# A change to a kernel

A Trainium2 kernel in raw Bass. Each change is traced through the code before it is run; then its result is given, and at the end why.

## The inputs

The reference program's inputs, by name, type and shape:

~~~text
L0_attn_x: float32 [8, 256, 128]
L0_attn_Wq: float32 [128, 128]
L0_attn_Wk: float32 [128, 128]
L0_attn_Wv: float32 [128, 128]
L0_attn_Wo: float32 [128, 128]
L0_attn_lq1: float32 [8]
L0_attn_lk1: float32 [8]
L0_attn_lq2: float32 [8]
L0_attn_lk2: float32 [8]
L0_ffn_Wr: float32 [128, 8]
L0_ffn_br: float32 [8]
L0_ffn_W1: float32 [8, 128, 512]
L0_ffn_b1: float32 [8, 512]
L0_ffn_g1: float32 [8, 512]
L0_ffn_be1: float32 [8, 512]
L0_ffn_W2: float32 [8, 512, 128]
L0_ffn_b2: float32 [8, 128]
L0_ffn_g2: float32 [8, 128]
L0_ffn_be2: float32 [8, 128]
~~~

## The kernel

This version passes the check below. Parts that the changes do not touch are left out, as marked.

~~~python
from contextlib import ExitStack
import math
import concourse.bass as bass
from concourse import mybir
F32 = mybir.dt.float32
BF16 = mybir.dt.bfloat16
I32 = mybir.dt.int32
U32 = mybir.dt.uint32
ALU = mybir.AluOpType
ACT = mybir.ActivationFunctionType
X = mybir.AxisListType.X
P = 128
BATCH, SEQ, DIM = 8, 256, 128
TOK = BATCH * SEQ
TT = TOK // P
NE, TOPK, FF = 8, 2, 512
FC = FF // P
SLOT_TILES = TOPK * TOK // P + NE - 1
PAIRS = (SLOT_TILES + 1) // 2
# ... lines 20 to 22 left out
VD = DIM // HEADS
SLOTS, MAXSLOT = 8, 6
LAMBDA_INIT = 0.8 - 0.6 * math.exp(-0.3 * 6)
GUARD = 2.0 ** 60
A_STEPS, B_STEPS, D_STEPS = 8, 3, 5
PACK = 8
YBASE = TOPK * TT
YRING = 4
# ... lines 31 to 38 stand in the diff
class Steps:
    def __init__(self, eng, sem, n=0):
        self.eng, self.sem, self.n = eng, sem, n
    def __call__(self, ins):
        self.begin(ins)
        self.settle()
    def begin(self, ins):
        ins.then_inc(self.sem, 1)
# ... lines 47 to 58 left out
def build(nc, x, Wq, Wk, Wv, Wo, lq1, lk1, lq2, lk2, Wr, br, W1, b1, g1, be1, W2, b2, g2, be2, out, stages=("f1", "at", "f2")):
    with ExitStack() as ctx:
# ... lines 61 to 64 left out
        banks = ctx.enter_context(nc.psum_tensor("bank", [P, 8, 512], F32))
        bank = [banks[:, i, :] for i in range(8)]
# ... lines 67 to 103 left out
        ones16 = sb("ones16", [P, P], BF16)
        before = sb("before", [P, P], BF16)
# ... lines 106 to 148 left out
        eid = sb("eid", [1, 40], I32)
# ... lines 150 to 156 left out
        picks = rank[:].rearrange("p a b -> p (a b)").bitcast(BF16)[:, 0:3 * NE * (BATCH + 1)].rearrange("p (n s e) -> p n s e", s=3, e=NE)
# ... lines 158 to 247 left out
        common = ("mv sd xn xnTp xnTc lgp top gexp picked rankp slot eid "
                  "xg0 xg1 xg2 xg3 xTp xTc h relu bn mv1 sq1 hTp hTc A ya mv2 sq2 yz yf yst0 yst1 "
                  "dest yld0 yld1 pcomb comb lstep gsum gTp gTc be2 be2a")
# ... lines 251 to 258 left out
        def first_row(t, k):
            u = TOPK * t + k
            return sems["f1"][f"xg{u}"], 16 * len(range(u, SLOT_TILES, 4)) + 16
# ... lines 262 to 264 left out
        def moe_sync(sp, S, first):
# ... lines 266 to 268 left out
            if first:
                for p in range(PAIRS):
                    k = min(2, SLOT_TILES - 2 * p)
# ... lines 272 to 277 left out
            for d in range(BATCH - 2):
# ... lines 279 to 281 left out
            sp.wait_ge(S["yst0"], 16 * PAIRS)
            sp.wait_ge(S["yst1"], 16 * (SLOT_TILES - PAIRS))
# ... lines 284 to 292 left out
        def load_tiles(sp, S, q):
            a, b = TABLES[q], TABLES[q + 1]
            where = lambda n: sp.value_load(addr[0:1, n:n + 1], min_val=0, max_val=(NE * TT + NE - 2) * P)
            sp.wait_ge(S["slot"], q + 1)
            first = [where(n) for n in range(a, a + 4)]
            sp.wait_ge(*scattered(q))
            for n in range(a, b):
                p = n // 2
                v = first[n - a] if n < a + 4 else where(n)
                if p >= 2:
# ... lines 303 to 309 stand in the diff
        def empty_rows(sp, S, e):
            sp.wait_ge(S["base"], 2)
            n = TT if e < NE else NE - 1
            sp.dma_start(xr_dram[e * TOK:e * TOK + n * P, :].rearrange("(p c) w -> p (c w)", p=P), row_buf[1][:, 0:n * ROW]
                         ).then_inc(sems["f1"]["xnst"], 16)
        def second_copies(sp, S, d):
            sp.wait_ge(S["xn"], 2 * d + 2)
            sp.wait_ge(sems["f1"]["xnst"], EMPTIED + 16 * d)
# ... lines 318 to 322 left out
        def scatter(pool, S, t):
# ... lines 324 to 329 left out
            for k in range(TOPK):
# ... lines 331 to 333 left out
                pool.indirect_dma_start(out=xr_dram, out_offset=bass.IndirectOffsetOnAxis(ap=slot2[:, c:c + 1], axis=0),
                                        in_=rows_of[t // HALF][:, t % HALF, k, :], in_offset=None
                                        ).then_inc(scattered(sum(t >= n for n in SCATTERED_BY[1:]))[0], 16)
        def moe_gpsimd(pool, S, first):
            if not first:
                tiles = [range(min(2, SLOT_TILES - 2 * p)) for p in range(PAIRS)]
                def numbers(p):
                    for j in tiles[p]:
                        pool.wait_ge(S[f"xg{2 * (p % 2) + j}"], 16 * (p // 2 + 1))
                    for j in tiles[p]:
                        n = 2 * p + j
                        last = pool.tensor_scalar(dest_u[:, n:n + 1], xgw[:, n % 4, DIM:ROW], spare[:, n:n + 1], None, ALU.min)
                    last.then_inc(S["dest"], 1)
                def outgoing(p):
                    pool.wait_ge(S["dest"], p + 1)
                    pool.wait_ge(S["yf"], p + 1)
                    for j in tiles[p]:
                        pool.indirect_dma_start(out=y_dram, out_offset=bass.IndirectOffsetOnAxis(ap=dest_u[:, 2 * p + j:2 * p + j + 1], axis=0),
                                                in_=yo[:, p % 2, j, :], in_offset=None).then_inc(S[f"yst{p % 2}"], 16)
                pool.wait_ge(S["base"], 3)
                numbers(0)
                numbers(1)
                scatter(pool, S, 12)
                scatter(pool, S, 13)
# ... lines 358 to 367 stand in the diff
                    if p == 4:
                        pool.wait_ge(S["top"], 1)
                        pool.tensor_tensor(gden[:], euler[:], mw[:], ALU.pow).then_inc(S["gexp"], 1)
                return
            pool.wait_ge(S["xnst"], 16)
            pool.wait_ge(S["slot"], 1)
            def gather(n, u):
# ... lines 375 to 377 left out
            tiles = [range(min(2, SLOT_TILES - 2 * p)) for p in range(PAIRS)]
# ... lines 379 to 391 left out
            for p in range(PAIRS - 4):
# ... lines 393 to 396 left out
            pool.tensor_scalar(picks[:, 0, 0, :], lo_iota[:, 0:NE], float(TT), None, ALU.mult).then_inc(F["base"], 1)
# ... lines 398 to 413 left out
            act.wait_ge(S["xnTp"], g + 1)
            if g == 3:
                act.wait_ge(S["lgp"], 1)
            act.copy(turned_slot(g), turn_bank(g)[:].rearrange("p (a b) -> p a b", a=4)).then_inc(S["xnTc"], 1)
        def routing_banks(d):
            rows_at, small = {BATCH - 2: (7, 0), BATCH - 1: (1, 0)}.get(d, (0, 1))
            small = bank[small]
# ... lines 421 to 427 stand in the diff
                act.wait_ge(S["lgp"], d - 1)
            act.copy(xnT[:, d % 2, 0:2, :], routing_banks(d)[0].rearrange("p (a b) -> p a b", a=2)).then_inc(S["xnTc"], 1)
        def turn_batch(pe, S, d):
            pe.wait_ge(S["xn"], 2 * d + 2)
            for j in range(2):
                t = 2 * d + j
                last = pe.transpose(routing_banks(d)[0][:, j * P:(j + 1) * P], rows_of[t // HALF][:, t % HALF, 0, 0:DIM], ident[:])
            last.then_inc(S["xnTp"], 1)
        def batch_logits(pe, S, d):
# ... lines 437 to 439 left out
            o = routing_banks(d)[1]
            pe.matmul(o.rearrange("p (a e) -> p a e", a=2), ones16[0:3, :], picked[0:3, 3:4, :].to_broadcast([3, 2, NE]), start=True, stop=False)
            for j in range(2):
                last = pe.matmul(o[:, j * NE:(j + 1) * NE], xnT[:, d % 2, j, :], wrs[:], start=False, stop=(j == 1))
            last.then_inc(S["lgp"], 1)
        def batch_ranks(pe, S, d):
            pe.wait_ge(S["picked"], d + 1)
            o = routing_banks(d)[2]
# ... lines 448 to 456 stand in the diff
            o = routing_banks(d)[1]
            for j in range(2):
                step.begin(dve.max(best8[:, 2 * d + j, :], o[:, j * NE:(j + 1) * NE]))
        def batch_places(dve, S, step, d):
            o = routing_banks(d)[1]
            step.settle()
            for j in range(2):
                step.begin(dve.max_index(place8[:, 2 * d + j, :], best8[:, 2 * d + j, :], o[:, j * NE:(j + 1) * NE]))
        def batch_marks(dve, S, step, d):
            step.settle()
            if d == 0:
                dve.wait_ge(S["base"], 5)
            t2 = slice(2 * d, 2 * d + 2)
            shape = [P, TOPK, 2, NE]
            step(dve.tensor_tensor(oh[:, :, t2, :], place8[:, t2, 0:TOPK].rearrange("p t k -> p k t")[:, :, :, None].to_broadcast(shape),
                                   lo_iota[:, None, None, 0:NE].to_broadcast(shape), ALU.is_equal))
            dve.tensor_tensor(picks[:, d, 1:3, :], oh[:, 0, t2, :], oh[:, 1, t2, :], ALU.add).then_inc(S["picked"], 1)
            dve.wait_ge(S["picked"], d + 1)
            if d == BATCH - 1:
                dve.wait_ge(S["base"], 7)
            with nc.allow_low_precision(reason="whole numbers up to 128 are exact in bf16"):
                total = dve.tensor_reduce(picks[:, d + 1, 0, :], picks[:, d].rearrange("p s e -> p e s"), X, ALU.add)
            if d < BATCH - 2:
                step(total)
            else:
                total.then_inc(S["base"], 1)
        def batch_slots(dve, S, step, d):
            dve.wait_ge(S["rankp"], d + 1)
            t2 = slice(2 * d, 2 * d + 2)
            if d in COUNTED:
                step.begin(dve.tensor_scalar(ntile_i[0:1], count_bank(COUNTED.index(d))[0:1], float(P - 1) if d == BATCH - 1 else 0.0, None, ALU.add))
            dve.tensor_tensor(gmix[:, :, t2, :], oh[:, :, t2, :],
                              routing_banks(d)[2].rearrange("p (a e) -> p a e", a=2)[:, None].to_broadcast([P, TOPK, 2, NE]),
                              ALU.mult).then_inc(S["pos"], 1)
            dve.wait_ge(S["pos"], 2 * d + 1)
            with nc.allow_low_precision(reason="one whole number and zeros"):
                dve.tensor_reduce(slot2[:].rearrange("p (k t) -> p k t", k=TOPK)[:, :, t2], gmix[:, :, t2, :], X, ALU.add).then_inc(S["pos"], 1)
# ... lines 494 to 510 left out
        def deviations(act, S, g, n=2):
# ... lines 512 to 516 left out
        def scalar_pair(act, S, first):
            x_at, h_at = pair_banks(S)
            def copy_xT(m, u, k=2):
                act.wait_ge(S["xTp"], m + 1)
                if not (isinstance(m, int) and m < 2):
                    act.wait_ge(S["h"], m - 1)
                act.activation(xT[:, u, 0:k, :], x_at[:, 0:k * P].rearrange("p (j e) -> p j e", j=k), ACT.Copy, bias=1.0).then_inc(S["xTc"], 1)
            def relu(m, u, k=2):
                act.wait_ge(S["h"], m + 1)
                if not (isinstance(m, int) and m < 2):
                    act.wait_ge(S["hTp"], m - 1)
                    act.wait_ge(S["bn"], m - 1)
                act.activation(hh[:, u, 0:k, :], banks[:, h_at[u]:h_at[u] + k, :], ACT.Relu).then_inc(S["relu"], 1)
            def copy_hT(n, u, k=2):
                act.wait_ge(S["hTp"], n + 1)
                if not (isinstance(n, int) and n < 2):
                    act.wait_ge(S["A"], n - 1)
                act.copy(hT[:, u, 0:k, :], banks[:, 5:5 + k, :]).then_inc(S["hTc"], 1)
            def sqrt1(m, u, k=2):
                act.wait_ge(S["mv1"], m + 1)
                act.activation(sd1[:, u, 0:k], mv1[:, u, 0:k, 1], ACT.Sqrt, bias=eps_c[:]).then_inc(S["sq1"], 1)
            def sqrt2(m, u, k=2):
                act.wait_ge(S["mv2"], m + 1)
                act.activation(sd2[:, u, 0:k], mv2[:, u, 0:k, 1], ACT.Sqrt, bias=eps_c[:]).then_inc(S["sq2"], 1)
            def finish(m, u, k=2):
                act.wait_ge(S["yz"], m + 1)
                if not (isinstance(m, int) and m < 2):
                    act.wait_ge(S[f"yst{u}"], (m - u) * (8 if first else 16))
                for j in range(k):
                    last = act.activation(yo[:, u, j, :], yz[:, u, j, :], ACT.Copy, scale=r2[:, u, j:j + 1])
                last.then_inc(S["yf"], 1)
            return copy_xT, relu, copy_hT, sqrt1, sqrt2, finish
        def moe_scalar(act, S, first):
# ... lines 550 to 581 left out
            def gates_turned():
                act.wait_ge(S["gTp"], 1)
                act.copy(gsT[:], gates_bank(first)).then_inc(S["gTc"], 1)
            if first:
                gates_turned()
            copy_xT, relu, copy_hT, sqrt1, sqrt2, finish = scalar_pair(act, S, first)
            def body(n, u, kx=2, kh=2, k=2, lag=True):
                copy_hT(n, u, k)
                if kx:
                    copy_xT(n + 2, u, kx)
                sqrt1(n, u, k)
                if lag:
                    sqrt2(n - 1, 1 - u)
                if kh:
                    relu(n + 1, 1 - u, kh)
                if lag:
                    finish(n - 1, 1 - u)
            if first:
                copy_xT(0, 0)
# ... lines 601 to 605 left out
                relu(0, 0)
                own_b2(1)
                copy_xT(1, 1)
                own_bias(act, 0, 4)
                body(0, 0, lag=False)
                own_bias(act, 4, 10)
                body(1, 1)
                own_bias(act, 10, 16)
# ... lines 614 to 624 stand in the diff
                gate_diagonals(act, (4, 5, 12, 13))
        def turn_rows(pe, S, g, first):
            pe.wait_ge(S["xn"], 4 * g + 4)
            for j in range(4):
                last = pe.transpose(turn_bank(g)[:, j * P:(j + 1) * P], xn[:, 4 * g + j, :], ident[:])
            last.then_inc(S["xnTp"], 1)
        def logits(pe, S, g, first):
            pe.wait_ge(S["xnTc"], g + 1)
# ... lines 633 to 636 left out
        def tensor_pair(pe, S):
            x_at, h_at = pair_banks(S)
            def turn_x(m, i, u, k=2):
                if not (isinstance(m, int) and m == 0):
                    pe.wait_ge(S["xTc"], m)
                for j in range(k):
                    pe.wait_ge(S[f"xg{2 * u + j}"], i * 16 + 16)
                    last = pe.transpose(x_at[:, j * P:j * P + P], xg[:, 2 * u + j, :], ident[:])
                last.then_inc(S["xTp"], 1)
            def hidden(m, u, es):
                pe.wait_ge(S["xTc"], m + 1)
                if h_at[0] == h_at[1]:
                    if not (isinstance(m, int) and m == 0):
                        pe.wait_ge(S["relu"], m)
                elif not (isinstance(m, int) and m < 2):
                    pe.wait_ge(S["relu"], m - 1)
                for j, e in enumerate(es):
                    last = pe.matmul(bank[h_at[u] + j][:], xT[:, u, j, :], w1s[:, bass.ds(e * FF, FF)], start=True, stop=True)
                last.then_inc(S["h"], 1)
            def turn_h(n, u, k=2):
                pe.wait_ge(S["relu"], n + 1)
                if not (isinstance(n, int) and n == 0):
                    pe.wait_ge(S["hTc"], n)
                for j in range(k):
                    for c in range(FC):
                        last = pe.transpose(bank[5 + j][:, c * P:c * P + P], hh[:, u, j, c * P:(c + 1) * P], ident[:])
                last.then_inc(S["hTp"], 1)
            def second(n, u, es):
                pe.wait_ge(S["hTc"], n + 1)
                if not (isinstance(n, int) and n < 1):
                    pe.wait_ge(S["ya"], n)
                for j, e in enumerate(es):
                    for c in range(FC):
                        last = pe.matmul(bank[7][:, j * DIM:(j + 1) * DIM], hT[:, u, j, c * P:(c + 1) * P],
                                         w2c[:, bass.ds(e * (FC * DIM) + c * DIM, DIM)], start=(c == 0), stop=(c == FC - 1))
                last.then_inc(S["A"], 1)
            return turn_x, hidden, turn_h, second
        def moe_tensor(pe, S, first):
            def keep_warm(n, bk):
                for _ in range(n):
                    pe.matmul(bank[bk][:], ones16[:], iota_rep[:, 0:64, :].rearrange("p a b -> p (a b)"), start=True, stop=True)
            if first:
# ... lines 679 to 696 left out
                for t in range(TT - 2, -1, -1):
                    w = TT - 1 - t
                    pe.matmul(bank[3][:, (t + 1) * NE:TT * NE].rearrange("p (a b) -> p a b", b=NE), ones16[:],
                              picked[:, t:t + 1, :].to_broadcast([P, w, NE]), start=False, stop=(t == 0),
                              skip_group_check=(t > 0))
                for t in range(TT):
                    last = pe.matmul(bank[4][:, 0:NE], ones16[:], picked[:, t, :], start=(t == 0), stop=(t == TT - 1))
# ... lines 704 to 715 left out
            def turn_gates():
                pe.wait_ge(S["gsum"], 1)
                pe.transpose(gates_bank(first), gsum[:], ident[:]).then_inc(S["gTp"], 1)
            if first:
                turn_gates()
            pe.wait_ge(S["eid"], 1 if first else 3)
            turn_x, hidden, turn_h, second = tensor_pair(pe, S)
            def body(n, i, u, e, kx=2, kh=2, k=2):
                turn_h(n, u, k)
                if kx:
                    turn_x(n + 2, i + 1, u, kx)
                if kh:
                    hidden(n + 1, 1 - u, e[2:2 + kh])
                second(n, u, e[0:k])
# ... lines 730 to 735 left out
            if first:
                pe.wait_ge(s_colc, 2 + NE - 1)
                turn_x(0, 0, 0)
                own_products(0)
                e = experts(pe, eid, 0, 6)
                pe.wait_ge(s_colc, 2 + NE)
                hidden(0, 0, e[0:2])
                own_products(1)
                turn_x(1, 0, 1)
                pe.wait_ge(S["gTc"], 1)
                pe.wait_ge(s_mixed, 3)
                turn_h(0, 0)
                turn_x(2, 1, 0)
                pe.wait_ge(s_w2c, 2)
                hidden(1, 1, e[2:4])
                pe.wait_ge(s_mixed, 4)
                second(0, 0, e[0:2])
                body(1, 0, 1, e[2:])
            with pe.Fori(1 if first else AHEAD // 2, PAIRS // 2 - 2) as i:
# ... lines 755 to 768 stand in the diff
                shared_bias(q)
            if not first:
                keep_warm(35, 6)
                combine_tensor(pe, S)
        BE2_BANKS = (0, 1, 2, 4)
        def row_stats(dve, S, a, b):
            for t in range(a, b):
                dve.bn_stats(stats[:, t, :], xs[:, t, :]).then_inc(sems["f1"]["lstep"], 1)
            for t in range(a, b):
                dve.wait_ge(sems["f1"]["lstep"], (0 if S is sems["f1"] else TT + 4 * PAIRS) + t + 1)
# ... lines 779 to 796 left out
        def pack_experts(dve, S, step, a, b):
            a = max(a - PACK + 1, 0)
            n = b - a
            step(dve.tensor_scalar(eidf[:], eidf[:], float(NE - 1), None, ALU.min))
            two, four = ecmp[:, 0:6, :].rearrange("p a b -> p (a b)"), ecmp[:, 6:12, :].rearrange("p a b -> p (a b)")
            step(dve.scalar_tensor_tensor(two[:, 0:46], eidf[:, 1:47], float(NE), eidf[:, 0:46], ALU.mult, ALU.add))
            step(dve.scalar_tensor_tensor(four[:, 0:44], two[:, 2:46], float(NE ** 2), two[:, 0:44], ALU.mult, ALU.add))
            dve.scalar_tensor_tensor(eid[:, a:b], four[:, a + 4:b + 4], float(NE ** 4), four[:, a:b], ALU.mult, ALU.add).then_inc(S["eid"], 1)
# ... lines 805 to 811 stand in the diff
                step.settle()
            step(dve.tensor_scalar(one(ntile_i), one(ntile_i), 7, None, ALU.arith_shift_right))
            step(dve.tensor_tensor(one(ntile), one(ntile_i), used[:, 0:NE], ALU.subtract))
            step.begin(dve.tensor_tensor(stride[:], stride[:], one(ntile), ALU.subtract))
            step(dve.tensor_tensor(one(tri), one(e_lt), ntile[0:1, None, :].to_broadcast([1, NE, NE]), ALU.mult))
            step(dve.tensor_reduce(one(start), one(tri), X, ALU.add))
            step(dve.tensor_tensor(one(end), one(start), one(ntile), ALU.add))
            shape = [1, n, NE]
            step(dve.tensor_tensor(ecmp[:, 0:n], tile_iota[0:1, 0:n, None].to_broadcast(shape), end[0:1, None, :].to_broadcast(shape), ALU.is_ge))
            step.begin(dve.tensor_reduce(eidf[:, a:b], ecmp[:, 0:n], X, ALU.add))
            gaps = ecmp[:, 24:24 + n]
            step(dve.tensor_tensor(gaps, ecmp[:, 0:n], stride[:, None, :].to_broadcast(shape), ALU.mult))
# ... lines 824 to 833 stand in the diff
            dve.wait_ge(S["slot"], q + 1)
            step.begin(dve.tensor_tensor(stride[:], used[:, 1:NE + 1], used[:, 0:NE], ALU.subtract))
            step(dve.tensor_scalar(first_at[:], tile_iota[0:1, 0:40], used[:, 0:1], float(P), ALU.add, ALU.mult))
        def gates(dve, S, step):
            dve.wait_ge(S["gexp"], 1)
            step(dve.tensor_scalar(m12[:, 0, :], gden[:], 2.0, 2.0, ALU.mult, ALU.add))
            step(dve.reciprocal(gate[:, 0, :], m12[:, 0, :]))
# ... lines 841 to 845 left out
        def late_norm(dve, S, step, d):
            a, b = 2 * d, 2 * d + 2
            dve.wait_ge(S["sd"], 2 * (BATCH - 2) + d - 5)
# ... lines 849 to 852 left out
        def first_routing(dve, S, step):
# ... lines 854 to 915 left out
            pack_experts(dve, S, step, 0, 40)
        def vector_pair(dve, S):
            ls = LoopSteps(dve, S["lstep"])
            PER, BEFORE = 4, TT if S is sems["f1"] else 0
            def stats1(m, u, k=2):
                dve.wait_ge(S["relu"], m + 1)
                if not (isinstance(m, int) and m < 2):
                    dve.wait_ge(S["sq1"], m - 1)
                for j in range(k):
                    last = dve.bn_stats(st1[:, u, j, :], hh[:, u, j, :])
                last.then_inc(S["bn"], 1)
            def moments1(m, u, k=2):
                dve.wait_ge(S["bn"], m + 1)
                dve.memset(hold[:, 0:1], 0.0)
                for j in range(k):
                    last = dve.bn_aggr(mv1[:, u, j, :], st1[:, u, j, :])
                last.then_inc(S["mv1"], 1)
            def y_part(m, u, es):
                k = len(es)
                ls.start(m * PER + BEFORE)
                dve.wait_ge(S["sq1"], m + 1)
                ls(dve.reciprocal(r1[:, u, 0:k], sd1[:, u, 0:k]))
                dve.wait_ge(S["A"], m + 1)
                for j, e in enumerate(es):
                    last = dve.scalar_tensor_tensor(yy[:, u, j, :], bank[7][:, j * DIM:(j + 1) * DIM], r1[:, u, j:j + 1],
                                                    b2p[:, bass.ds(e * DIM, DIM)], ALU.mult, ALU.add)
                last.then_inc(S["ya"], 1)
                dve.wait_ge(S["ya"], m + 1)
                ls(dve.tensor_scalar(yy[:, u, 0:k, :], yy[:, u, 0:k, :], 0.0, None, ALU.max))
                for j in range(k):
                    last = dve.bn_stats(st2[:, u, j, :], yy[:, u, j, :])
                last.then_inc(S["lstep"], 1)
                dve.wait_ge(S["lstep"], m * PER + BEFORE + 3)
                dve.memset(hold[:, 1:2], 0.0)
                for j in range(k):
                    last = dve.bn_aggr(mv2[:, u, j, :], st2[:, u, j, :])
                last.then_inc(S["mv2"], 1)
            def y_norm(m, u, es):
                k = len(es)
                ls.base, ls.n = m * PER + BEFORE, 3
                dve.wait_ge(S["sq2"], m + 1)
                if not (isinstance(m, int) and m < 2):
                    dve.wait_ge(S["yf"], m - 1)
                dve.reciprocal(r2[:, u, 0:k], sd2[:, u, 0:k]).then_inc(S["lstep"], 1)
                for j, e in enumerate(es):
                    last = dve.scalar_tensor_tensor(yz[:, u, j, :], yy[:, u, j, :], mv2[:, u, j, 0:1], g2b[:, bass.ds(e * DIM, DIM)],
                                                    ALU.subtract, ALU.mult)
                last.then_inc(S["yz"], 1)
            return stats1, moments1, y_part, y_norm
        def expert_loop_vector(dve, S, step, first):
            stats1, moments1, y_part, y_norm = vector_pair(dve, S)
            def body(n, u, es=None, k=2, kh=2):
                moments1(n, u, k)
                if es is not None:
                    y_part(n - 1, 1 - u, es)
                    y_norm(n - 1, 1 - u, es)
                if kh:
                    stats1(n + 1, 1 - u, kh)
            left = [min(2, max(0, SLOT_TILES - 2 * p)) for p in range(PAIRS + 2)]
            if first:
                stats1(0, 0)
                e = experts(dve, eid, 0, 2)
                body(0, 0)
                body(1, 1, e)
            with dve.Fori(1 if first else AHEAD // 2, PAIRS // 2 - 2) as i:
                e = experts(dve, eid, i * 4 - 2, 4)
# ... lines 982 to 985 left out
            e = experts(dve, eid, 2 * PAIRS - 10, 8)
            for n in range(PAIRS - 4, PAIRS):
                body(n, n % 2, e[2 * (n - PAIRS + 4):2 * (n - PAIRS + 4) + 2], k=left[n], kh=left[n + 1])
            e = experts(dve, eid, SLOT_TILES - 1, 1)
            y_part(PAIRS - 1, (PAIRS - 1) % 2, e)
            y_norm(PAIRS - 1, (PAIRS - 1) % 2, e)
# ... lines 992 to 1044 left out
        def turns(eng, turn):
            for t in range(BATCH + 2):
                turn(t, t % 2)
        def stages_of(t):
            return [not isinstance(t, int) or 0 <= t - k < BATCH for k in range(4)]
        def att_gpsimd(pool, S):
            def rows(b, ks):
# ... lines 1052 to 1057 left out
                for k in ks:
                    for t in (2 * b, 2 * b + 1):
                        c = k * TT + t
                        pool.indirect_dma_start(out=yk4[:, t % (2 * YRING), k, :], out_offset=None, in_=y_dram[0:SLOT_TILES * P, :],
# ... lines 1062 to 1087 left out
            pool.wait_ge(S["yst0"], 8 * PAIRS)
            pool.wait_ge(S["yst1"], 8 * PAIRS)
            rows(0, (0, 1))
            for t in range(BATCH + 3):
# ... lines 1092 to 1102 left out
                if 4 <= t <= BATCH + 1:
# ... lines 1104 to 1108 left out
                if A_ and t not in (0, BATCH - 1):
                    pool.wait_ge(A["xn"], t + 1)
                    combine(t + 1)
                if D_ and t != BATCH + 2:
# ... lines 1113 to 1116 left out
                if 4 <= t < BATCH - 2:
# ... lines 1118 to 1124 left out
                if 1 <= t < BATCH - 2:
# ... lines 1126 to 1129 left out
        def att_scalar(act):
# ... lines 1131 to 1136 left out
            copy_xT, relu, copy_hT, sqrt1, sqrt2, finish = scalar_pair(act, F, False)
            def half_values(s, seq):
                act.wait_ge(A["o"], seq * 2 + s + 1)
                act.copy(oTs[:, s].rearrange("p a e -> p (a e)"), bank[s][:]).then_inc(A["oTv"], 1)
            def squares(d):
                act.wait_ge(A["dstep"], d * D_STEPS + 3)
                act.activation(osq, od[:], ACT.Square).then_inc(A["dstep"], 1)
            def outputs_turned(d, at=bank[7]):
                act.wait_ge(A["oTp"], d + 1)
                act.copy(oT[:], at[:, 0:2 * P]).then_inc(A["oTc"], 1)
            def turn(t, par):
# ... lines 1148 to 1159 left out
                if D_:
                    half_values(1, d)
# ... lines 1162 to 1168 left out
                if C_:
                    expo(0)
                    if t == BATCH + 1:
                        squares(d)
# ... lines 1173 to 1176 left out
                if 4 <= t <= BATCH + 1:
                    turned_batch(act, F, t - 4)
                if D_ and t <= BATCH:
                    squares(d)
# ... lines 1181 to 1208 left out
                if D_:
                    outputs_turned(d)
                if C_:
                    expo(6)
                    half_values(0, c)
                    expo(7)
                if t == BATCH + 1:
                    copy_xT(0, 0)
                if A_:
                    turned(kT, bank[2][:], "k", 0, t, par)
# ... lines 1219 to 1257 stand in the diff
            st(pool.tensor_scalar(first, row_id[:], 65.0, 64.0, ALU.is_ge, ALU.mult))
            st(pool.tensor_tensor(jcol, row_id[:], first, ALU.subtract))
            st(pool.tensor_scalar(jcol, jcol, 1.0, None, ALU.subtract))
            st(pool.tensor_scalar(first, jcol, 0.0, None, ALU.is_equal))
            st(pool.tensor_scalar(jback, first, 256.0, None, ALU.mult))
            st(pool.tensor_tensor(jback, jback, jcol, ALU.add))
            io, io64 = lo_iota[:], lo_iota[:, 0:64]
            st(pool.tensor_scalar(mlhs[:, 0, :], io, jcol, None, ALU.is_equal))
# ... lines 1266 to 1276 left out
        def att_tensor(pe):
            def keep_warm(n, bk=3):
                for _ in range(n):
                    pe.matmul(bank[bk][:], ones16[:], iota_rep[:, 0:64, :].rearrange("p a b -> p (a b)"), start=True, stop=True)
            F = sems["f2"]
            pe.wait_ge(sems["f1"]["ya"], PAIRS)
# ... lines 1283 to 1294 left out
            def turn(t, par):
# ... lines 1296 to 1367 left out
                for g in range(1, HEADS + 1):
# ... lines 1369 to 1393 left out
                    if t == BATCH + 1 and g == 8:
                        pe.wait_ge(F["eid"], 1)
                        turn_x(0, 0, 0)
# ... lines 1397 to 1418 left out
                    if t == BATCH + 1 and g == 5:
                        batch_ranks(pe, F, t - 4)
                    if D_ and g == 5:
                        if A_:
                            pe.wait_ge(A["vc"], t * 2 + 2)
                        turn_outputs(d)
                    if D_ and g == 6:
                        output_products(d)
                    if 4 <= t <= BATCH and g == 6:
# ... lines 1428 to 1434 left out
            def turn_outputs(d, at=bank[7]):
                pe.wait_ge(A["onorm"], d + 1)
                for u in range(2):
                    last = pe.transpose(at[:, u * P:u * P + P], od[:, u].rearrange("p a e -> p (a e)"), ident[:])
                last.then_inc(A["oTp"], 1)
            def output_products(d, at=bank[7]):
                pe.wait_ge(A["oTc"], d + 1)
                for u in range(2):
                    last = pe.matmul(at[:, (2 + u) * P:(3 + u) * P], oT[:, u * P:u * P + P], wqkvo[:, 3, :], start=True, stop=True)
# ... lines 1444 to 1450 stand in the diff
            turn_batch(pe, F, d - 1)
            turn_x(1, 0, 1)
            turn_h(0, 0)
            pe.wait_ge(A["ow"], d + 1)
# ... lines 1455 to 1482 stand in the diff
                S = sems["f1"]
                if b:
                    dve.wait_ge(S["yld1"], landed(1))
                for k in range(TOPK):
                    for t in range(2 * b, 2 * b + 2):
                        if b == 0:
                            dve.wait_ge(*first_row(t, k))
# ... lines 1490 to 1556 left out
            def weigh(d):
# ... lines 1558 to 1560 left out
                second = rsum[:].rearrange("p u (j s g) -> p (u j) s g", s=2, g=4)[:, :, 1, :]
                d_step(dve.tensor_scalar(second, second, neg_lam[:], None, ALU.mult))
# ... lines 1563 to 1574 left out
            def rms(d):
                dve.wait_ge(A["rms"], d + 1)
                if isinstance(d, int) and d == BATCH - 1:
# ... lines 1578 to 1583 left out
            def turn(t, par):
                A_, B_, C_, D_ = stages_of(t)
                b, d = t - 1, t - 3
                a_step.start(t * A_STEPS)
                b_step.start(b * B_STEPS)
                d_step.start(d * D_STEPS)
                if A_:
                    dve.wait_ge(sems["f1"]["comb"], t + 1)
                    statistics(t)
                routed = t - 4 if t >= 4 else None
# ... lines 1594 to 1601 stand in the diff
                    norm(t)
                if B_:
                    row_max(b, 0)
# ... lines 1605 to 1610 stand in the diff
                    batch_best(dve, F, step, routed)
                if B_:
                    row_max(b, 2)
                if routed is not None:
                    batch_places(dve, F, step, routed)
                if t == BATCH + 1:
# ... lines 1617 to 1622 stand in the diff
                    row_max(b, 3)
                if A_:
                    split(t, 1)
                if B_:
                    row_max(b, 4)
                if routed is not None and t != BATCH + 1:
                    batch_marks(dve, F, step, routed)
                if A_:
# ... lines 1631 to 1633 left out
                if routed is not None:
                    batch_slots(dve, F, step, routed)
                if D_:
                    residual(d)
                if B_:
                    row_max(b, 5)
                    max_parts(b)
                if A_:
                    assert a_step.n == A_STEPS, a_step.n
                if B_:
                    assert b_step.n == B_STEPS, b_step.n
                if D_:
# ... lines 1646 to 1652 stand in the diff
            late_norm(dve, F, step, d - 1)
            weigh(d)
            outputs(d)
            stats1(0, 0)
# ... lines 1657 to 1689 stand in the diff
            st(pool.tensor_copy(b1hi[:, 0, :], b1s))
            st(pool.tensor_tensor(b1lo[:], b1s, b1hi[:, 0, :], ALU.subtract))
            st(pool.tensor_copy(b1hi[:, 1, :], b1lo[:]))
            st(pool.tensor_tensor(b1lo[:], b1lo[:], b1hi[:, 1, :], ALU.subtract))
            st(pool.tensor_copy(b1hi[:, 2, :], b1lo[:]))
            for j in range(3):
                pool.dma_start(b1p[j:j + 1, :], b1hi[:, j, :]).then_inc(s_b1d, 16)
        def hidden_weights(pe, experts_):
# ... lines 1698 to 1700 left out
            for e in experts_:
# ... lines 1702 to 1705 left out
                pe.matmul(b[:], ones16[:], b1p[:, e * FF:(e + 1) * FF], start=False, stop=True).then_inc(s_cols, 1)
# ... lines 1707 to 1734 left out
        def _(sp):
# ... lines 1736 to 1750 left out
            sp.wait_ge(s_out, 16 * BATCH)
        @block.gpsimd
        def _(pool):
# ... lines 1754 to 1772 left out
            st(pool.memset(ones16[:], 1.0))
            pool.affine_select(out=before[:], in_=ones16[:], compare_op=ALU.is_gt, fill=0.0, base=0,
# ... lines 1775 to 1842 left out
def kernel(**inputs):
# ... lines 1844 to 1853 left out
    args.append(nc.dram_tensor("out_0_dram", (BATCH, SEQ, DIM), F32, kind="ExternalOutput").ap())
# ... lines 1855 to 1857 left out
~~~

## The check

Each version is built for the chip and then run in the instruction-level simulator with its race detector on. The run must end, and the outputs must be finite and agree with the reference within bounds. A version can fail by a data race, a semaphore race, a deadlock, NaN or inf, wrong values, a read of memory that it has not written, or a refusal by the build. The simulator fills memory that was never written with NaN and refuses most reads of bytes that still belong to an earlier tile.

## Change 1, to the kernel above

~~~diff
--- before.py
+++ after.py
@@ -31,8 +31,8 @@
 ROW = DIM + 1
 HALF = TT // 2
 NOWHERE = 16384.0
-AHEAD = 4
-TABLES = (0, 2 * AHEAD, 20, SLOT_TILES)
+AHEAD = 6
+TABLES = (0, 8, 16, SLOT_TILES)
 def experts(eng, eid, n, count):
     v = eng.value_load(eid[0:1, bass.ds(n, 1)], min_val=0, max_val=NE ** PACK - 1)
     return [(v >> (3 * k)) & (NE - 1) for k in range(count)]
@@ -303,7 +303,7 @@
                     sp.wait_ge(S["xTp"], p - 1)
                     sp.wait_ge(S["dest"], p - 1)
                 sp.dma_start(xgw[:, n % 4, :], xr_dram[bass.ds(v, P), :]).then_inc(S[f"xg{n % 4}"], 16)
-        SCATTERED_BY = (0, 8, 14, TT)
+        SCATTERED_BY = (0, 8, 12, TT)
         def scattered(q):
             semaphore, rows_before = (first_row(0, 0), first_row(0, 1), (sems["f2"]["sc"], 0))[q]
             return semaphore, rows_before + 16 * TOPK * (SCATTERED_BY[q + 1] - SCATTERED_BY[q])
@@ -358,10 +358,12 @@
                 numbers(2)
                 outgoing(0)
                 numbers(3)
+                outgoing(1)
+                numbers(4)
+                numbers(5)
                 scatter(pool, S, 14)
                 scatter(pool, S, 15)
-                numbers(4)
-                for p in range(1, PAIRS):
+                for p in range(2, PAIRS):
                     outgoing(p)
                     if p + 4 < PAIRS:
                         numbers(p + 4)
@@ -421,7 +423,7 @@
             return bank[rows_at][:, 0:2 * P], small[:, 0:2 * NE], small[:, 2 * NE:4 * NE]
         COUNTED = (4, BATCH - 2, BATCH - 1)
         def count_bank(q):
-            return routing_banks(4)[2][:, 0:NE] if q == 0 else bank[0][:, 64 * q:64 * q + NE]
+            return bank[0][:, 128:128 + NE] if q == 2 else routing_banks(COUNTED[q])[2][:, 0:NE]
         def turned_batch(act, S, d):
             act.wait_ge(S["xnTp"], d + 1)
             if d >= 2:
@@ -448,9 +450,9 @@
             pe.matmul(o.rearrange("p (a e) -> p a e", a=2), ones16[:], picks[:, d, 0, None, :].to_broadcast([P, 2, NE]), start=True, stop=False)
             pe.matmul(o[:, NE:2 * NE], ones16[:], picks[:, d, 1, :], start=False, stop=False)
             last = pe.matmul(o, before[:], picks[:, d, 1:3, :].rearrange("p s e -> p (s e)"), start=False, stop=True)
-            if d >= BATCH - 2:
+            if d == BATCH - 1:
                 pe.wait_ge(S["base"], d + 1)
-                last = pe.matmul(count_bank(d - 5), ones16[:], picks[:, d + 1, 0, :], start=True, stop=True)
+                last = pe.matmul(count_bank(2), ones16[:], picks[:, d + 1, 0, :], start=True, stop=True)
             last.then_inc(S["rankp"], 1)
         def batch_best(dve, S, step, d):
             dve.wait_ge(S["lgp"], d + 1)
@@ -614,11 +616,11 @@
             with act.Fori(1 if first else AHEAD // 2, PAIRS // 2 - 2) as i:
                 for u in range(2):
                     body(i * 2 + u, u)
-            if not first:
-                gates_turned()
             left = [min(2, max(0, SLOT_TILES - 2 * p)) for p in range(PAIRS + 2)]
             for n in range(PAIRS - 4, PAIRS):
                 body(n, n % 2, kx=left[n + 2], kh=left[n + 1], k=left[n])
+                if n == PAIRS - 3 and not first:
+                    gates_turned()
             sqrt2(PAIRS - 1, (PAIRS - 1) % 2, left[PAIRS - 1])
             finish(PAIRS - 1, (PAIRS - 1) % 2, left[PAIRS - 1])
             if not first:
@@ -755,14 +757,14 @@
                 e = experts(pe, eid, i * 4, 6)
                 for u in range(2):
                     body(i * 2 + u, i, u, e[2 * u:])
-            if not first:
-                turn_gates()
             left = [min(2, max(0, SLOT_TILES - 2 * p)) for p in range(PAIRS + 2)]
             e = experts(pe, eid, 2 * PAIRS - 8, 7)
             pe.wait_ge(s_be2x, 3)
-            pe.wait_ge(S["gTc"], 1)
             for n in range(PAIRS - 4, PAIRS):
+                if n == PAIRS - 3 and not first:
+                    turn_gates()
                 if n == PAIRS - 1:
+                    pe.wait_ge(S["gTc"], 1)
                     shared_bias(0)
                 body(n, n // 2, n % 2, e[2 * (n - PAIRS + 4):], kx=left[n + 2], kh=left[n + 1], k=left[n])
             for q in range(1, 4):
@@ -805,7 +807,7 @@
         def tile_table(dve, S, step, q):
             one = lambda v: v[0:1]
             a, b = TABLES[q], TABLES[q + 1]
-            n, final = b - a, b == SLOT_TILES
+            n = b - a
             if q == 0:
                 step(dve.memset(eidf[:], float(NE - 1)))
             else:
@@ -824,10 +826,13 @@
             begun = lg[0:1].rearrange("p a b -> p (a b)")[:, 0:n]
             step(dve.tensor_reduce(begun, gaps, X, ALU.add))
             dve.scalar_tensor_tensor(addr[:, a:b], begun, float(P), first_at[:, 0:n], ALU.mult, ALU.add).then_inc(S["slot"], 1)
-            pack_experts(dve, S, step, a, b)
-            if final:
+        def table_experts(dve, S, step, q):
+            pack_experts(dve, S, step, TABLES[q], TABLES[q + 1])
+            if q == 2:
                 dve.tensor_tensor(mw[:], best8[:, :, 1], best8[:, :, 0], ALU.subtract).then_inc(S["top"], 1)
-                return
+        def tiles_used(dve, S, step, q):
+            one = lambda v: v[0:1]
+            n = TABLES[q + 1] - TABLES[q]
             step(dve.tensor_scalar(one(start), one(start), float(n), None, ALU.min))
             step(dve.scalar_tensor_tensor(one(end), one(end), float(n), one(start), ALU.min, ALU.subtract))
             step(dve.tensor_tensor(used[:, 0:NE], used[:, 0:NE], one(end), ALU.add))
@@ -1219,39 +1224,51 @@
             turns(act, turn)
             d = BATCH - 1
             act.activation(spad, eps_c[:], ACT.Sqrt)
+            half_values(1, d)
             deviations(act, F, d - 1)
-            half_values(1, d)
             relu(0, 0)
             copy_xT(1, 1)
             turned_batch(act, F, d - 1)
+            squares(d)
             copy_hT(0, 0)
-            squares(d)
             relu(1, 1)
             act.wait_ge(A["msq"], BATCH)
             act.activation(orr[:], oms[:], ACT.Sqrt).then_inc(A["rms"], 1)
             sqrt1(0, 0)
+            outputs_turned(d, bank[1])
             copy_xT(2, 0)
-            outputs_turned(d, bank[1])
             copy_hT(1, 1)
-            relu(2, 0)
             deviations(act, F, d)
             sqrt2(0, 0)
             sqrt1(1, 1)
+            relu(2, 0)
             turned_batch(act, F, d)
             finish(0, 0)
             copy_xT(3, 1)
             copy_hT(2, 0)
-            relu(3, 1)
             sqrt2(1, 1)
             sqrt1(2, 0)
+            relu(3, 1)
             finish(1, 1)
             copy_hT(3, 1)
             copy_xT(4, 0)
             sqrt1(3, 1)
             sqrt2(2, 0)
             relu(4, 0)
+            finish(2, 0)
+            copy_hT(4, 0)
             copy_xT(5, 1)
-            finish(2, 0)
+            sqrt1(4, 0)
+            sqrt2(3, 1)
+            relu(5, 1)
+            finish(3, 1)
+            copy_hT(5, 1)
+            copy_xT(6, 0)
+            sqrt1(5, 1)
+            sqrt2(4, 0)
+            relu(6, 0)
+            finish(4, 0)
+            copy_xT(7, 1)
         def mask_factors(pool):
             st = Steps(pool, s_mask)
             jcol, first, jback = mrow[:, 0:1], mrow[:, 1:2], mrow[:, 2:3]
@@ -1444,7 +1461,7 @@
                 last.then_inc(A["res"], 1)
             turn_x, hidden, turn_h, second = tensor_pair(pe, F)
             turns(pe, turn)
-            d, e = BATCH - 1, experts(pe, eid, 0, 2 * AHEAD)
+            d, e = BATCH - 1, experts(pe, eid, 0, 8)
             hidden(0, 0, e[0:2])
             turn_values(d)
             pe.wait_ge(A["x2"], d)
@@ -1455,28 +1472,36 @@
             batch_logits(pe, F, d - 1)
             hidden(1, 1, e[2:4])
             pe.wait_ge(F["xnTc"], d)
+            turn_outputs(d, bank[1])
             second(0, 0, e[0:2])
-            turn_outputs(d, bank[1])
             batch_ranks(pe, F, d - 1)
+            output_products(d, bank[1])
             turn_h(1, 1)
             turn_x(2, 1, 0)
-            output_products(d, bank[1])
             hidden(2, 0, e[4:6])
             second(1, 1, e[2:4])
             turn_batch(pe, F, d)
+            turn_h(2, 0)
             turn_x(3, 1, 1)
-            turn_h(2, 0)
             batch_logits(pe, F, d)
             hidden(3, 1, e[6:8])
             second(2, 0, e[4:6])
             batch_ranks(pe, F, d)
             turn_h(3, 1)
             pe.wait_ge(F["eid"], 2)
-            later = experts(pe, eid, 2 * AHEAD, 2)
+            later = experts(pe, eid, 8, 6)
             turn_x(4, 2, 0)
+            hidden(4, 0, later[0:2])
             second(3, 1, e[6:8])
-            hidden(4, 0, later)
+            turn_h(4, 0)
             turn_x(5, 2, 1)
+            hidden(5, 1, later[2:4])
+            second(4, 0, later[0:2])
+            turn_h(5, 1)
+            turn_x(6, 3, 0)
+            hidden(6, 0, later[4:6])
+            second(5, 1, later[2:4])
+            turn_x(7, 3, 1)
         def att_vector(dve, step):
             a_step, b_step, d_step = (LoopSteps(dve, A[n]) for n in ("astep", "bstep", "dstep"))
             def early_combine(b):
@@ -1594,8 +1619,6 @@
                 if t >= 4:
                     dve.wait_ge(A["x2"], t - 3)
                     row_stats(dve, F, 2 * (t - 4), 2 * (t - 4) + 2)
-                if t == BATCH + 1:
-                    tile_table(dve, F, step, 0)
                 if D_:
                     weigh(d)
                 if A_:
@@ -1605,6 +1628,8 @@
                 if D_:
                     outputs(d)
                     mean_squares(d)
+                if t == BATCH + 1:
+                    tile_table(dve, F, step, 0)
                 if B_:
                     row_max(b, 1)
                 if routed is not None:
@@ -1617,6 +1642,9 @@
                     batch_marks(dve, F, step, routed)
                 if D_:
                     rms(d)
+                if t == BATCH + 1:
+                    table_experts(dve, F, step, 0)
+                    tiles_used(dve, F, step, 0)
                 if A_:
                     split(t, 0)
                 if B_:
@@ -1646,7 +1674,7 @@
                     assert d_step.n == D_STEPS, d_step.n
             turns(dve, turn)
             stats1, moments1, y_part, y_norm = vector_pair(dve, F)
-            d, e = BATCH - 1, experts(dve, eid, 0, 2 * AHEAD - 2)
+            d, e = BATCH - 1, experts(dve, eid, 0, 6)
             d_step.start(d * D_STEPS)
             dve.wait_ge(A["x2"], d)
             row_stats(dve, F, 2 * d - 2, 2 * d)
@@ -1657,33 +1685,45 @@
             mean_squares(d)
             batch_best(dve, F, step, d - 1)
             batch_places(dve, F, step, d - 1)
+            batch_marks(dve, F, step, d - 1)
             rms(d)
             moments1(0, 0)
-            batch_marks(dve, F, step, d - 1)
+            stats1(1, 1)
             batch_slots(dve, F, step, d - 1)
-            stats1(1, 1)
+            tile_table(dve, F, step, 1)
             residual(d, bank[1])
             dve.wait_ge(A["x2"], BATCH)
             row_stats(dve, F, 2 * d, TT)
             y_part(0, 0, e[0:2])
+            table_experts(dve, F, step, 1)
+            y_norm(0, 0, e[0:2])
             late_norm(dve, F, step, d)
-            y_norm(0, 0, e[0:2])
             moments1(1, 1)
-            tile_table(dve, F, step, 1)
+            stats1(2, 0)
+            tiles_used(dve, F, step, 1)
+            y_part(1, 1, e[2:4])
             batch_best(dve, F, step, d)
             batch_places(dve, F, step, d)
             batch_marks(dve, F, step, d)
-            y_part(1, 1, e[2:4])
-            batch_slots(dve, F, step, d)
-            stats1(2, 0)
             y_norm(1, 1, e[2:4])
             moments1(2, 0)
-            tile_table(dve, F, step, 2)
             stats1(3, 1)
             y_part(2, 0, e[4:6])
+            batch_slots(dve, F, step, d)
+            y_norm(2, 0, e[4:6])
             moments1(3, 1)
-            y_norm(2, 0, e[4:6])
             stats1(4, 0)
+            e = experts(dve, eid, 6, 4)
+            tile_table(dve, F, step, 2)
+            y_part(3, 1, e[0:2])
+            y_norm(3, 1, e[0:2])
+            moments1(4, 0)
+            stats1(5, 1)
+            table_experts(dve, F, step, 2)
+            y_part(4, 0, e[2:4])
+            y_norm(4, 0, e[2:4])
+            moments1(5, 1)
+            stats1(6, 0)
         def bias_parts(pool, st):
             pool.wait_ge(s_dve, 1)
             pool.wait_ge(s_ld_w, 16 * 7)
~~~

### Trace

1. The hunks, in the diff's order.
   - `AHEAD` goes 4 to 6, so both `Fori` loops start at 3. `TABLES` becomes (0, 8, 16, 39).
   - `SCATTERED_BY` becomes (0, 8, 12, TT), so tiles 12 and 13 move to the `sc` semaphore.
   - GpSimd: `outgoing(1)`, `numbers(4)` and `numbers(5)` come before scatters 14 and 15.
   - `count_bank`: q=1 now reads the rank output of batch 6 in bank 0, and q=2 keeps bank 0 columns 128:136.
   - `batch_ranks`: the extra count matmul and the `base` wait remain for d=7 only.
   - Scalar and tensor tails: the gate transpose moves to n == PAIRS-3 = 17, and the `gTc` wait to n = 19.
   - `tile_table` splits into `tile_table`, `table_experts` and `tiles_used`.
   - `att_scalar`, `att_tensor`, `att_vector`: the pair steps run on to pair 6 or 7, in a changed order (banks 0, 1, 7; semaphores `mv1`, `sq1`, `sq2`, `yz`, `A`, `eid`).

2. Sizes: SLOT_TILES = 2*2048/128 + 7 = 39 and PAIRS = 20. Do the table limits hold for every routing? Table 0 counts 8 token tiles, 2048 rows. The eight remainders sum to a multiple of 128 and to at most 8*127 = 1016, so at most 896, which leaves at least 16 - 7 = 9 full tiles against 8 needed. Table 1 counts 12 tiles, 3072 rows, leaving at least 24 - 7 = 17 against 16. Both hold.

3. Does `count_bank(1)` hold a count over 12 tiles? In `batch_ranks` for d=6, `picks[:, 6, 0]` is the starting value `TT` * e that GpSimd wrote for expert e plus the sum over batches 0..5, and `before` adds earlier rows only. With `before` as a strict mask, partition 0 of columns 16:24 holds the base `TOK` * e plus the counts before batch 6, which is tiles 0..11. That agrees with `SCATTERED_BY`. The line building `before` is partly left out, but q=0 takes the same form.

4. Without `pe.wait_ge(S["base"], 7)` at d=6, is `picks[:, 7, 0]` ordered before `batch_ranks(7)` reads it? The reduction of d=6 precedes the d=7 write that raises `picked` to 8, on VectorE. The Trainium skill's PSUM page states that VectorE's queue is strict FIFO, and between them stand `step` waits on later VectorE results. The kernel's own `stats1` likewise signals only its last `bn_stats`. This closes on the `picked` wait.

5. Expert words. `pack_experts(16, 39)` rewrites from 16-7 = 9. The PE reads `eid[8]` (tiles 8..13) after `eid` reaches 2, and VectorE reads `eid[6]` (tiles 6..9). Both words come from pack (8, 16), columns 1..15, and neither is touched later. `gaps` for q=2 spans rows 24..46 of `ecmp`, whose size is left out. It does not overlap rows 0..22.

6. Bank 1 and bank 7. `turn_outputs(d, bank[1])` follows `onorm`, and `turn_batch(d)` waits `xn` 16, produced by `late_norm(d)`, which VectorE issues after `residual` has read bank 1. `second(0, 0)` in bank 7 still comes after `wait_ge(F["xnTc"], d)`. Both orders hold.

7. GpSimd ring: pair 5 needs `xTp` 4 and `dest` 4, pair 7 needs `xTp` 6 and `dest` 6. `numbers(3)` and `numbers(5)` precede `outgoing(2)`, so the loads do not wait on the late outgoing pairs. The gate transpose bank is in left-out lines, so its overlap with bodies 17 and 18 cannot be judged.

8. Now the cross order of ScalarE and VectorE in the attention tail. The waits are:
   - `sqrt1(m)`: `act.wait_ge(S["mv1"], m + 1)`.
   - `sqrt2(m)`: `act.wait_ge(S["mv2"], m + 1)`, then increments `sq2`.
   - `y_norm(m)`: `dve.wait_ge(S["sq2"], m + 1)`.
   - `moments1(m)`: increments `mv1` once.

   Pair 0 and 1: VectorE issues `y_norm(0)` then `moments1(1)`; ScalarE issues `sqrt2(0, 0)` then `sqrt1(1, 1)`. `mv2` 1 comes from `y_part(0)` before. These agree.
   Pair 1 and 2: VectorE `y_norm(1, 1)` then `moments1(2, 0)`; ScalarE `sqrt2(1, 1)` then `sqrt1(2, 0)`. These agree.

9. Pair 2 and 3: does the order agree? The new VectorE order is `y_part(2, 0, ...)`, `batch_slots(dve, F, step, d)`, `y_norm(2, 0, ...)`, `moments1(3, 1)`; the diff removes the old `y_norm(2, 0, ...)` that stood after `moments1(3, 1)`. ScalarE keeps `copy_hT(3, 1)`, `copy_xT(4, 0)`, `sqrt1(3, 1)`, `sqrt2(2, 0)`.
   - VectorE at `y_norm(2)` waits `sq2` >= 3. The only increments are `sqrt2(0)`, `sqrt2(1)`, `sqrt2(2)`, so it needs `sqrt2(2, 0)`.
   - ScalarE reaches `sqrt1(3, 1)` first and waits `mv1` >= 4. The increments so far are `moments1(0)`, `(1)`, `(2)`, which give 3. The fourth is `moments1(3, 1)`, behind `y_norm(2)` on VectorE.

   Each waits for an instruction queued behind the other's wait.

10. Could another producer raise either count? `mv1` is incremented in `moments1` and `sq2` in `sqrt2` in the printed code, and `S` is the same `f2` set for `vector_pair(dve, F)` and `scalar_pair(act, F, False)`. The earlier turns issue `stats1`/`copy_xT(0, 0)` only at the start of pair 0, not another `moments1` or `sqrt2`. Each engine executes its own stream in order, so neither wait can be skipped. The old order, `moments1(3, 1)` before `y_norm(2, 0)`, supplied `mv1` 4 first.

11. The same inversion repeats one pair on: VectorE has `y_norm(3, 1)` before `moments1(4, 0)`, while ScalarE has `sqrt1(4, 0)` before `sqrt2(3, 1)`. It would block again.

12. Weighing: table bounds, counts, banks 0, 1 and 7 and the picks ordering close. The size of `ecmp` and the gate bank stay open in unseen lines. The cycle of step 9 is met on every schedule with `mv1` at 3 and `sq2` at 2, before the loops of the second feed-forward stage start. The forecast is a hang between ScalarE and VectorE.

Verdict before the run: it deadlocks (chance of passing: 3 in 100).

### Result

The version deadlocked.

~~~text
DeadlockException: Deadlock detected!
simulate(): machine quiescent with 7 timeline(s) still parked — deadlock:
  Core 0: ACT waits for DVE, DVE waits for ACT.
  The program has branches, so an instruction said to be still to come may never run.
  Core 0: ACT is stuck at I-2523 (Activation, kernel.py:539): f2_mv1 (Sem233) is 3 and must be >= 4. DVE I-8787 (BNStatsAggregate, kernel.py:936) would add 1, but comes 8 instructions after I-8776, where DVE is stuck; 8 more instructions would add to it.
  Core 0: DVE is stuck at I-8776 (EventSemaphore, just before kernel.py:964): f2_sq2 (Sem240) is 2 and must be >= 3. ACT I-2525 (Activation, kernel.py:542) would add 1, but comes 1 instruction after I-2523, where ACT is stuck; 9 more instructions would add to it.
  Core 0: PL is stuck at I-1525 (RegisterMove, just before kernel.py:351): f2_yf (Sem242) is 2 and must be >= 3. ACT I-2533 (Activation, kernel.py:548) would add 1, but comes 6 instructions after I-2523, where ACT is stuck; 9 more instructions would add to it.
  Core 0: SP is stuck at I-375 (EventSemaphore, just before kernel.py:305): f2_xTp (Sem228) is 5 and must be >= 6. PE I-6358 (Matmult, kernel.py:646) would add 1, but comes 11 instructions after I-6345, where PE is stuck; 6 more instructions would add to it.
  Core 0: PE is stuck at I-6345 (EventSemaphore, just before kernel.py:664): f2_relu (Sem231) is 4 and must be >= 5. ACT I-2529 (Activation, kernel.py:531) would add 1, but comes 3 instructions after I-2523, where ACT is stuck; 7 more instructions would add to it.
~~~

## Trying a fix

Steps 9 and 11 found it: ACT's `f2_mv1` at 3 of 4 is `sqrt1(3, 1)`, DVE's `f2_sq2` at 2 of 3 is `y_norm(2, 0)`. Issuing `sqrt2` first keeps VectorE's new order; pair 5 (`sqrt1(5, 1)`, `sqrt2(4, 0)`) needs it too.

~~~diff
--- before.py
+++ after.py
@@ -1253,18 +1253,18 @@
             copy_hT(3, 1)
             copy_xT(4, 0)
+            sqrt2(2, 0)
             sqrt1(3, 1)
-            sqrt2(2, 0)
             relu(4, 0)
             finish(2, 0)
             copy_hT(4, 0)
             copy_xT(5, 1)
+            sqrt2(3, 1)
             sqrt1(4, 0)
-            sqrt2(3, 1)
             relu(5, 1)
             finish(3, 1)
             copy_hT(5, 1)
             copy_xT(6, 0)
+            sqrt2(4, 0)
             sqrt1(5, 1)
-            sqrt2(4, 0)
             relu(6, 0)
             finish(4, 0)
~~~

`sqrt2(2, 0)` needs `mv2` 3 from `y_part(2)`, whose `sq1` 3 and `A` 3 are supplied earlier; it frees `y_norm(2)`, then `moments1(3)` gives `mv1` 4. Pairs 4 and 5 follow alike, and the loop meets `moments1(6)` first as its body expects. The main risk is a fault the hang hid, chiefly the bank of the moved gate transpose, which rests on a left-out line. A pass is likely. Chance of passing: 82 in 100.

The patched version passed the check.

The run confirms that the hang is gone; the patched version was not run on a chip. The patch cures the fault: it swaps ScalarE's instructions and adds or loosens no wait. It gives up ScalarE's `sqrt1`-first order in three places, so `sqrt1(3, 1)` now also stands behind `mv2` 3. No run tested any one of the three swaps alone. The forecast's doubt about the gate bank guessed at a left-out line.

## Why change 1 failed

The deciding rule comes from the code: an engine's wait is met only by increments that do not lie behind it, either in its own queue or through another engine's wait. Before the change, `moments1(3, 1)` stood ahead of `y_norm(2, 0, e[4:6])` on VectorE, which protected ScalarE's order. A chip would hang too (not run): the Trainium skill's hang-debugging page names an unsatisfiable set of semaphore waits as a cause.

The trace in hindsight. The forecast was right, and step 9 decided it.

Step 1 says "both `Fori` loops start at 3"; three printed loops use `AHEAD // 2`, on ScalarE, TensorE and VectorE.
Step 9 says "The only increments are" three `sqrt2` calls; later ones exist too, such as `sqrt2(3, 1)` and `sqrt2(4, 0)`, but all lie behind the stuck instruction.
Step 10 says earlier turns issue `stats1`; `stats1(0, 0)` stands after `turns(dve, turn)`.

Step 11's second inversion is real, and a third follows at `sqrt1(5, 1)` and `sqrt2(4, 0)`; the patched version reorders both. Steps 3, 5, 6, 7 and 10 touch left-out lines. The patched version keeps the `ecmp` and gate-bank code, so those doubts did not fail the check.

To carry over. When a change reorders steps on one engine, list the semaphore waits and increments of that engine and of the engines it exchanges semaphores with in issue order. A wait may need an increment that is queued behind another engine's wait, but such needs must never close a cycle, between two engines or through a third.
